# PE filler matmuls that keep the array busy at the MoE-to-attention hand-over and at the prefetch of the next batch

A Trainium2 kernel in raw Bass, reviewed for correctness before it was run.

## The reference

~~~python
import numpy as np
import jax
import jax.numpy as jnp
def _softmax(x, axis=-1):
    return jax.nn.softmax(x, axis=axis)
def _gelu(x):
    return jax.nn.gelu(x, approximate=True)
def _silu(x):
    return jax.nn.silu(x)
def _sigmoid(x):
    return jax.nn.sigmoid(x)
def _layernorm(x, axis=-1, eps=1e-05):
    m = jnp.mean(x, axis=axis, keepdims=True)
    v = jnp.var(x, axis=axis, keepdims=True)
    return (x - m) / jnp.sqrt(v + eps)
def _scatter_add(tgt, idx, src, axis=0):
    return tgt.at[idx].add(src)
def _segment_sum(src, seg, n):
    return jax.ops.segment_sum(src, seg, n)
kernel_name = 'mk_seq_postln_d2_jaxref_r4_633cd6'
def setup_inputs(seed: int=0):
    np.random.seed(seed)
    _w = jnp.asarray
    def _L0_attn_setup():
        import jax, jax.numpy as jnp
        import numpy as np
        DELTA_SCALE = 0.99
        DELTA_MIN = 0.01
        def _scan_combine(left, right):
            a_l, u_l = left
            a_r, u_r = right
            return (a_l * a_r, a_r * u_l + u_r)
        key = jax.random.key(seed)
        ks = jax.random.split(key, 6)
        B, S, Dm, N = (8, 1024, 256, 16)
        x = jax.random.normal(ks[0], (B, S, Dm), dtype=jnp.float32)
        A = jax.random.normal(ks[1], (N,), dtype=jnp.float32) * 0.1 - 1.0
        W_b = jax.random.normal(ks[2], (N, Dm), dtype=jnp.float32) / np.sqrt(Dm)
        b_b = jnp.zeros((N,), dtype=jnp.float32)
        W_c = jax.random.normal(ks[3], (Dm, N), dtype=jnp.float32) / np.sqrt(N)
        b_c = jnp.zeros((Dm,), dtype=jnp.float32)
        D = jnp.ones((Dm,), dtype=jnp.float32)
        W_t = jax.random.normal(ks[4], (1, Dm), dtype=jnp.float32) / np.sqrt(Dm)
        b_t = jnp.zeros((1,), dtype=jnp.float32)
        W_o = jax.random.normal(ks[5], (Dm, Dm), dtype=jnp.float32) / np.sqrt(Dm)
        b_o = jnp.zeros((Dm,), dtype=jnp.float32)
        return {'x': x, 'A': A, 'W_b': W_b, 'b_b': b_b, 'W_c': W_c, 'b_c': b_c, 'D': D, 'W_t': W_t, 'b_t': b_t, 'W_o': W_o, 'b_o': b_o}
    _L0_attn_in = _L0_attn_setup()
    def _L0_ffn_setup():
        import jax, jax.numpy as jnp
        import numpy as np
        E = 8
        D = 256
        H = 512
        TOP_K = 2
        key = jax.random.key(seed)
        k_x, k_g, k_w1, k_w2 = jax.random.split(key, 4)
        B, S = (4, 512)
        inp = {'input': jax.random.normal(k_x, (B, S, D), dtype=jnp.float32), 'Wg': jax.random.normal(k_g, (D, E), dtype=jnp.float32) * 0.02, 'W1': jax.random.normal(k_w1, (E, D, H), dtype=jnp.float32) * 0.02, 'b1': jnp.zeros((E, H), dtype=jnp.float32), 'W2': jax.random.normal(k_w2, (E, H, D), dtype=jnp.float32) * 0.02, 'b2': jnp.zeros((E, D), dtype=jnp.float32)}
        return inp
    _L0_ffn_in = _L0_ffn_setup()
    def _L1_attn_setup():
        import jax, jax.numpy as jnp
        import numpy as np
        D = 256
        H = 16
        DH = D // H
        key = jax.random.key(seed)
        ks = jax.random.split(key, 7)
        s = 0.02
        return {'z': jax.random.normal(ks[0], (8, 256, D), dtype=jnp.float32), 'ln_w': jnp.ones((D,), dtype=jnp.float32), 'ln_b': jnp.zeros((D,), dtype=jnp.float32), 'W_qkv': jax.random.normal(ks[1], (D, 3 * D), dtype=jnp.float32) * s, 'b_qkv': jnp.zeros((3 * D,), dtype=jnp.float32), 'W_proj': jax.random.normal(ks[2], (D, D), dtype=jnp.float32) * s, 'b_proj': jnp.zeros((D,), dtype=jnp.float32)}
    _L1_attn_in = _L1_attn_setup()
    def _L1_ffn_setup():
        import jax, jax.numpy as jnp
        import numpy as np
        BLOCK = 16
        _GRID = jnp.array([0.0, 0.5, 1.0, 1.5, 2.0, 3.0, 4.0, 6.0], dtype=jnp.float32)
        _MID = jnp.array([0.25, 0.75, 1.25, 1.75, 2.5, 3.5, 5.0], dtype=jnp.float32)
        def fp4_quant_dequant(x):
            shape = x.shape
            xb = x.reshape(shape[:-1] + (shape[-1] // BLOCK, BLOCK))
            scale = jnp.max(jnp.abs(xb), axis=-1, keepdims=True) / 6.0
            scale = jnp.maximum(scale, jnp.float32(1e-12))
            xn = xb / scale
            idx = jnp.searchsorted(_MID, jnp.abs(xn))
            q = _GRID[idx] * jnp.sign(xn) * scale
            return q.reshape(shape)
        def fp4_linear(x, w):
            xq = fp4_quant_dequant(x)
            wq = fp4_quant_dequant(w)
            return jnp.einsum('bsk,nk->bsn', xq, wq)
        key = jax.random.key(seed)
        k1, k2, k3, k4 = jax.random.split(key, 4)
        H, I = (256, 704)
        x = jax.random.normal(k1, (4, 1024, H), dtype=jnp.float32)
        w_gate = jax.random.normal(k2, (I, H), dtype=jnp.float32) * 0.02
        w_up = jax.random.normal(k3, (I, H), dtype=jnp.float32) * 0.02
        w_down = jax.random.normal(k4, (H, I), dtype=jnp.float32) * 0.02
        return {'x': x, 'w_gate': w_gate, 'w_up': w_up, 'w_down': w_down}
    _L1_ffn_in = _L1_ffn_setup()
    _d = {'L0_attn_x': _L0_attn_in['x'], 'L0_attn_A': _L0_attn_in['A'], 'L0_attn_W_b': _L0_attn_in['W_b'], 'L0_attn_b_b': _L0_attn_in['b_b'], 'L0_attn_W_c': _L0_attn_in['W_c'], 'L0_attn_b_c': _L0_attn_in['b_c'], 'L0_attn_D': _L0_attn_in['D'], 'L0_attn_W_t': _L0_attn_in['W_t'], 'L0_attn_b_t': _L0_attn_in['b_t'], 'L0_attn_W_o': _L0_attn_in['W_o'], 'L0_attn_b_o': _L0_attn_in['b_o'], 'L0_ffn_Wg': _L0_ffn_in['Wg'], 'L0_ffn_W1': _L0_ffn_in['W1'], 'L0_ffn_b1': _L0_ffn_in['b1'], 'L0_ffn_W2': _L0_ffn_in['W2'], 'L0_ffn_b2': _L0_ffn_in['b2'], 'L1_attn_ln_w': _L1_attn_in['ln_w'], 'L1_attn_ln_b': _L1_attn_in['ln_b'], 'L1_attn_W_qkv': _L1_attn_in['W_qkv'], 'L1_attn_b_qkv': _L1_attn_in['b_qkv'], 'L1_attn_W_proj': _L1_attn_in['W_proj'], 'L1_attn_b_proj': _L1_attn_in['b_proj'], 'L1_ffn_w_gate': _L1_ffn_in['w_gate'], 'L1_ffn_w_up': _L1_ffn_in['w_up'], 'L1_ffn_w_down': _L1_ffn_in['w_down']}
    _x0 = _d['L0_attn_x']
    _d['L0_attn_x'] = jax.random.normal(jax.random.fold_in(jax.random.key(seed), 1), (4, 1024, 256), dtype=_x0.dtype)
    del _x0
    return _d
def reference(L0_attn_x, L0_attn_A, L0_attn_W_b, L0_attn_b_b, L0_attn_W_c, L0_attn_b_c, L0_attn_D, L0_attn_W_t, L0_attn_b_t, L0_attn_W_o, L0_attn_b_o, L0_ffn_Wg, L0_ffn_W1, L0_ffn_b1, L0_ffn_W2, L0_ffn_b2, L1_attn_ln_w, L1_attn_ln_b, L1_attn_W_qkv, L1_attn_b_qkv, L1_attn_W_proj, L1_attn_b_proj, L1_ffn_w_gate, L1_ffn_w_up, L1_ffn_w_down):
    def _L0_attn_ref(x, A, W_b, b_b, W_c, b_c, D, W_t, b_t, W_o, b_o):
        import jax, jax.numpy as jnp
        import numpy as np
        DELTA_SCALE = 0.99
        DELTA_MIN = 0.01
        def _scan_combine(left, right):
            a_l, u_l = left
            a_r, u_r = right
            return (a_l * a_r, a_r * u_l + u_r)
        delta = jax.nn.sigmoid(jnp.einsum('bsd,od->bso', x, W_t) + b_t)
        delta = delta * DELTA_SCALE + DELTA_MIN
        Bu = jnp.einsum('bsd,nd->bsn', x, W_b) + b_b
        A_exp = jnp.exp(A[None, None, :] * delta)
        _, h = jax.lax.associative_scan(_scan_combine, (A_exp, Bu), axis=1)
        outputs = jnp.einsum('bsn,dn->bsd', h, W_c) + b_c
        y = outputs + x * D[None, None, :]
        y = jnp.einsum('bsd,od->bso', y, W_o) + b_o
        return y
    def _L0_ffn_ref(input, Wg, W1, b1, W2, b2):
        import jax, jax.numpy as jnp
        import numpy as np
        E = 8
        D = 256
        H = 512
        TOP_K = 2
        logits = jnp.einsum('bsd,de->bse', input, Wg)
        probs = jax.nn.softmax(logits, axis=-1)
        top_vals, top_idx = jax.lax.top_k(probs, TOP_K)
        top_vals = top_vals / jnp.sum(top_vals, axis=-1, keepdims=True)
        onehot = jax.nn.one_hot(top_idx, E, dtype=input.dtype)
        mask = jnp.sum(onehot, axis=2)
        scores = jnp.sum(onehot * top_vals[..., None], axis=2)
        xm = input[None] * jnp.moveaxis(mask, -1, 0)[..., None]
        h = jnp.einsum('ebsd,edh->ebsh', xm, W1) + b1[:, None, None, :]
        h = jax.nn.relu(h)
        y = jnp.einsum('ebsh,ehd->ebsd', h, W2) + b2[:, None, None, :]
        out = jnp.sum(y * jnp.moveaxis(scores, -1, 0)[..., None], axis=0)
        return out
    def _L1_attn_ref(z, ln_w, ln_b, W_qkv, b_qkv, W_proj, b_proj):
        import jax, jax.numpy as jnp
        import numpy as np
        D = 256
        H = 16
        DH = D // H
        b, n, d = z.shape
        mu = jnp.mean(z, axis=-1, keepdims=True)
        var = jnp.var(z, axis=-1, keepdims=True)
        zn = (z - mu) / jnp.sqrt(var + 1e-05) * ln_w + ln_b
        qkv = (zn @ W_qkv + b_qkv).reshape(b, n, 3, H, DH)
        q = qkv[:, :, 0].transpose(0, 2, 1, 3)
        k = qkv[:, :, 1].transpose(0, 2, 1, 3)
        v = qkv[:, :, 2].transpose(0, 2, 1, 3)
        scale = 1.0 / jnp.sqrt(jnp.asarray(DH, dtype=z.dtype))
        scores = jnp.einsum('bhqd,bhkd->bhqk', q, k) * scale
        attn = jax.nn.softmax(scores, axis=-1)
        msa = jnp.einsum('bhqk,bhkd->bhqd', attn, v)
        msa_cat = msa.transpose(0, 2, 1, 3).reshape(b, n, d)
        out = msa_cat @ W_proj + b_proj
        return z + out
    def _L1_ffn_ref(x, w_gate, w_up, w_down):
        import jax, jax.numpy as jnp
        import numpy as np
        BLOCK = 16
        _GRID = jnp.array([0.0, 0.5, 1.0, 1.5, 2.0, 3.0, 4.0, 6.0], dtype=jnp.float32)
        _MID = jnp.array([0.25, 0.75, 1.25, 1.75, 2.5, 3.5, 5.0], dtype=jnp.float32)
        def fp4_quant_dequant(x):
            shape = x.shape
            xb = x.reshape(shape[:-1] + (shape[-1] // BLOCK, BLOCK))
            scale = jnp.max(jnp.abs(xb), axis=-1, keepdims=True) / 6.0
            scale = jnp.maximum(scale, jnp.float32(1e-12))
            xn = xb / scale
            idx = jnp.searchsorted(_MID, jnp.abs(xn))
            q = _GRID[idx] * jnp.sign(xn) * scale
            return q.reshape(shape)
        def fp4_linear(x, w):
            xq = fp4_quant_dequant(x)
            wq = fp4_quant_dequant(w)
            return jnp.einsum('bsk,nk->bsn', xq, wq)
        gate = fp4_linear(x, w_gate)
        y = fp4_linear(x, w_up)
        h = jax.nn.silu(gate) * y
        return fp4_linear(h, w_down)
    x = L0_attn_x
    x = _layernorm(x + _L0_attn_ref(x, L0_attn_A, L0_attn_W_b, L0_attn_b_b, L0_attn_W_c, L0_attn_b_c, L0_attn_D, L0_attn_W_t, L0_attn_b_t, L0_attn_W_o, L0_attn_b_o), axis=-1)
    x = _layernorm(x + _L0_ffn_ref(x, L0_ffn_Wg, L0_ffn_W1, L0_ffn_b1, L0_ffn_W2, L0_ffn_b2), axis=-1)
    x = _layernorm(x + _L1_attn_ref(x, L1_attn_ln_w, L1_attn_ln_b, L1_attn_W_qkv, L1_attn_b_qkv, L1_attn_W_proj, L1_attn_b_proj), axis=-1)
    x = _layernorm(x + _L1_ffn_ref(x, L1_ffn_w_gate, L1_ffn_w_up, L1_ffn_w_down), axis=-1)
    return x
_drawn_inputs = setup_inputs
def setup_inputs(seed=0):
    import zlib
    import numpy as np
    out = dict(_drawn_inputs(seed))
    spreads = {'L0_attn_b_b': (0.0, 0.1),
     'L0_attn_b_c': (0.0, 0.1),
     'L0_attn_D': (1.0, 0.2),
     'L0_attn_b_o': (0.0, 0.1),
     'L0_ffn_b1': (0.0, 0.357),
     'L0_ffn_b2': (0.0, 0.1),
     'L1_attn_ln_w': (1.0, 0.6),
     'L1_attn_ln_b': (0.0, 0.8),
     'L1_attn_b_qkv': (0.0, 0.494),
     'L1_attn_b_proj': (0.0, 0.286)}
    factors = {'L1_attn_W_qkv': 5.798, 'L1_attn_W_proj': 3.19}
    for name, (base, spread) in spreads.items():
        noise = np.random.default_rng([zlib.crc32(name.encode()), seed]).standard_normal(out[name].shape)
        drawn = base * np.exp(spread * noise) if base else spread * noise
        out[name] = jnp.asarray(drawn.astype(out[name].dtype))
    for name, factor in factors.items():
        out[name] = (out[name] * factor).astype(out[name].dtype)
    return out
~~~

## The kernel before

This version passed the check below.

Parts that the change does not touch are left out, as marked.

~~~python
from contextlib import ExitStack
import numpy as np
import concourse.bass as bass
from concourse import mybir
F32 = mybir.dt.float32
F32R = mybir.dt.float32r
U32 = mybir.dt.uint32
ALU = mybir.AluOpType
ACT = mybir.ActivationFunctionType
AX = mybir.AxisListType
P = 128
B, S, D = 4, 1024, 256
N = 16
TT = S // P
DC = D // P
HALF = 512
QW = HALF // 2
NH = S // HALF
E, HID = 8, 512
HC = HID // P
HEADS, DH = 16, 16
NP = HEADS // 2
NB = 4
CH = P // DH
KT = S // P
STACK = 3 * DH
MROWS = STACK + 2
ROW = 64
LEAD, START = 14, 8
FETCH, UPPER = 2, 10
SOON, LATER = 1, 6
I = 704
IH = I // 2
BLK = 16
IC = (I + P - 1) // P
WP = 88
WT = I // WP
LN_EPS = 1e-5
STEP = float(2 ** 22 + 16)
FINE = 2.0 ** -22
UNDER = FINE * (1.0 - 2.0 ** -22)
FLOOR = 1.0 + 2.0 ** -18
BIG = 3.0e38
ST = 256
SA = ST // P
TILES = 2 * B * S // ST + E - 1
T2 = 2 * TT
NG = B * TT // T2
DW = D + E
COLS = TILES * SA
# ... lines 51 to 67 left out
def transformer(nc, xT, state_cols, WtT, WbT, Wc4, WoT, Dv, bo, sel, Wg, W1, b1, W2, b2, rev,
                lnw_d, lnb_d, Wqkv, bqkv_d, Wproj, bproj, w_gate, w_up, w_down, ident_d, out):
    ctx = ExitStack()
    with ctx:
        def sb(name, shape, dt=F32):
            return ctx.enter_context(nc.sbuf_tensor(name, shape, dt))
        def sem(name):
            return ctx.enter_context(nc.semaphore(name))
# ... lines 76 to 93 left out
        X = sb("X", [P, TT, D])
        XT = sb("XT", [P, DC, S])
# ... lines 96 to 153 left out
        V = sb("V", [P, KT, HEADS, 32])
        Pb = sb("Pb", [P, 2, 4, HALF])
        OT = sb("OT", [P, 4, S])
        MX = sb("MX", [P, 2, 2, TT, 2])
        NM = sb("NM", [P, 2, 2, TT // 2])
        NMs = sb("NMs", [P, 2, 2, TT // 2], F32R)
        MR = sb("MR", [2 * TT, 2, P], F32R)
# ... lines 161 to 187 left out
        GT = XT[:, 0, 0:HALF].rearrange("p (c o n) -> p c o n", c=DC, o=DC)
        HmT = XT[:, 1, 0:D].rearrange("p (o n) -> p o n", o=DC)
        Hm = XT[:, 1, D:2 * D]
        XN = Vf[:, 2 * S:4 * S].rearrange("p (t d) -> p t d", t=TT)
        Xin = XT[:, :, :].rearrange("p c s -> p (c s)").rearrange("p (t d) -> p t d", t=TT)
        Y1, Y2 = (v.rearrange("p (t d) -> p t d", t=TT) for v in (Qhf, Khf))
        R, ZN = Y1, Y2
        OP = OTf.rearrange("p (u n) -> p u n", u=NP)
        Ql = [OT[:, 3, :], Ql1[:, :]]
        Kl = [OT[:, 2, :], Kl1[:, :]]
        ON = [Pb[:, k, 0, 0:D] for k in range(2)]
        MT = XT
        XQ = Pf[0]
        OB = XQ.rearrange("p (t d) -> p t d", t=TT)
        XW = Pf[1][:, TT * D // 2:]
        XFh, XFl = Qs[:, 0:2, :], Qs[:, 2:4, :]
        XTH, XTL = Ks[:, 2:4, :], Qs[:, 2:4, :]
        SGb, Hb, qn_h, qm_h, HQ = (OTf[:, k * I:(k + 1) * I] for k in range(5))
        HT = Pf[1][:, 0:IC * P].rearrange("p (c n) -> p c n", c=IC)
        XM = [XW[:, 2 * D:4 * D], OTf[:, 5 * I:5 * I + 2 * D]]
# ... lines 208 to 210 left out
        PS = ctx.enter_context(nc.psum_tensor("PS", [P, 8, HALF], F32))
        def h_dram(name, shape):
            return nc.dram_tensor(name, shape, F32, kind="Internal").ap()
# ... lines 214 to 230 left out
        UN = 2 * TT
        NU = 2 * NP
        QT = TT // 2
        SLOTS = NU * UN + NU
        STK, KST = 16 * 12, 16 * 6
# ... lines 236 to 245 left out
        F = {k: Flow(sem("f_" + k), v) for k, v in flows.items()}
        CHAIN, AHEAD = 82, 13
        F["ahead"].per = AHEAD
        F["chain"].per = CHAIN
        C = {k: Count(sem("c_" + k)) for k in (
# ... lines 251 to 270 left out
        LAST = (NU * UN - UN - LEAD) // 2
# ... lines 272 to 286 left out
        WN = [Khf[0:WP, :].rearrange("p (t k) -> p t k", t=WT),
# ... lines 288 to 300 left out
        N_CONST, N_LATE = 16 * 10, 16 * 7
        N_TURNS = (4, 8, len(turns))
# ... lines 303 to 761 left out
        def _(pe):
# ... lines 763 to 773 left out
            for c in range(DC):
                ins = pe.matmul(PS[:, 5, 0:E], ones_sq[:, :], wg_sb[:, c, :], start=(c == 0), stop=(c == DC - 1))
            C["wgs"].inc(ins)
            pe.wait_ge(s_wq, 16 * B)
            for m, w in enumerate((wt_sb, wb_sb)):
                for h in range(NH):
                    for c in range(DC):
                        for b in range(B):
                            ins = pe.matmul(PS[32 * b:32 * b + 32, 2 * m + h, :], w[:, c, :],
                                            xTb[b][:, c, h * HALF:(h + 1) * HALF], start=(c == 0), stop=(c == DC - 1),
                                            skip_group_check=True)
            ins.then_inc(s_proT, 1)
            pe.wait_ge(C["hm"].sem, 1)
            for o in range(DC):
                ins = pe.transpose(PS[:, 6, o * P:(o + 1) * P], Hm[:, o * P:(o + 1) * P], ident[:, :])
            C["ht"].inc(ins)
            pe.wait_ge(C["gte"].sem, 1)
            pe.wait_ge(C["wgc"].sem, 1)
            for c in range(DC):
                for o in range(DC):
                    ins = pe.matmul(PS[:, 5, (c + 1) * E:(c + 2) * E], GT[:, c, o, :], wgc[:, o, :], start=(o == 0), stop=(o == DC - 1))
            C["gw"].inc(ins)
            pe.wait_ge(C["hte"].sem, 1)
            pe.wait_ge(C["gw"].sem, 2)
            for o in range(DC):
                ins = pe.matmul(PS[:, 5, 4 * E:5 * E], HmT[:, o, :], wgc[:, o, :], start=(o == 0), stop=(o == DC - 1))
            C["hw"].inc(ins)
            pe.wait_ge(C["hw"].sem, 2)
            pe.wait_ge(s_scan, 2)
            def state_out(h):
                b = h // 2
                if h >= 2:
                    pe.wait_ge(C["lc"].sem, h - 1)
                for q in range(4):
                    if h >= 2:
                        pe.wait_ge(C["xn"].sem, 4 * (h - 2) + q + 1)
                    t = 4 * (h % 2) + q
                    o = PS[:, t, 0:DW]
                    for c in range(DC):
                        pe.matmul(o, xTb[b][:, c, t * P:(t + 1) * P], Gm[:, c, :], start=(c == 0), stop=False)
                    C["l0"].inc(pe.matmul(o, hh_sb[:, t * P:(t + 1) * P], Hz[:, b, :], start=False, stop=True))
            def identities(n, bank):
                for _ in range(n):
                    pe.matmul(PS[:, bank, 0:P], ident[:, :], ident[:, :], start=True, stop=True)
            def warm(n, bank):
                for _ in range(n):
                    ins = pe.matmul(PS[:, bank, :], ident[:, :], wproj[:, :, :].rearrange("p c n -> p (c n)"), start=True, stop=True)
            def ranks(g):
                h = 4 + 2 * g
                pe.wait_ge(C["mk"].sem, g + 1)
                pe.wait_ge(C["xn"].sem, 4 * h + 2)
                pe.wait_ge(C["lc"].sem, h + 1)
                m2 = M2[:, :, :].rearrange("p e t -> p (e t)")
                pe.matmul(PS[:, 0, DW:DW + E * T2], below[:, :], m2, start=True, stop=True)
                C["rk"].inc(pe.matmul(PS[:, 1, DW:DW + E * T2], ones_sq[:, :], m2, start=True, stop=True))
            pe.wait_ge(s_late, N_LATE)
            for h in range(2 * B):
                if h == 6:
                    ranks(0)
                    pe.wait_ge(C["rd"].sem, 1)
                state_out(h)
            ranks(1)
            warm(14, 2)
            pe.wait_ge(C["lh"].sem, 1)
            for b in range(B):
                pe.wait_ge(C["ah"].sem, b + 1)
                for n in range(2 * TT):
                    ins = pe.matmul(PS[:, 3, 0:COLS], lowhot[b][:, n, :], highhot[b][:, n, :],
                                    start=(b == 0 and n == 0), stop=(b == B - 1 and n == 2 * TT - 1))
            C["ix"].inc(ins)
            def x_turn(k):
                pe.wait_ge(C[("xa", "xb", "xc")[k % 3]].sem, 16 * SA * (k // 3 + 1))
                if k:
                    pe.wait_ge(C["tl"].sem, k)
                for c in range(DC):
                    for a in range(SA):
                        ins = pe.transpose(PS[:, 0, c * ST + a * P:c * ST + (a + 1) * P], Xm[k % 3][:, a, c * P:(c + 1) * P], ident[:, :])
                C["tp"].inc(ins)
            def first_layer(k):
                pe.wait_ge(C["tl"].sem, k + 1)
                pe.wait_ge(C["wl"].sem, k + 1)
                for hc in range(HC):
                    if k >= 2:
                        pe.wait_ge(C["hr"].sem, HC * (k - 2) + hc // 2 * 2 + 2)
                    for c in range(DC):
                        for q, (w, x) in enumerate(((W1h, XTh), (W1h, XTl), (W1l, XTh))):
                            ins = pe.matmul(PS[:, 2 + 2 * (k % 2) + hc // 2, hc % 2 * ST:(hc % 2 + 1) * ST],
                                            w[k % 2][:, c, hc * P:(hc + 1) * P], x[k % 2][:, c, :],
                                            start=(c == 0 and q == 0), stop=(c == DC - 1 and q == 2))
                    C["hp"].inc(ins)
            def second_layer(k):
                pe.wait_ge(C["hr"].sem, HC * (k + 1))
                pe.wait_ge(C["w2a" if k % 2 == 0 else "w2b"].sem, 16 * (k // 2 + 1))
                if k >= 2:
                    pe.wait_ge(C["ye"].sem, k - 1)
                for a in range(SA):
                    for hc in range(HC):
                        ins = pe.matmul(PS[:, 6 + k % 2, a * D:(a + 1) * D], HTm[k % 2][:, hc, a * P:(a + 1) * P],
                                        W2t[k % 2][:, hc, :], start=(hc == 0), stop=(hc == HC - 1))
                    C["yp"].inc(ins)
            x_turn(0)
            for k in range(TILES):
                first_layer(k)
                if k + 1 < TILES:
                    x_turn(k + 1)
                if k:
                    second_layer(k - 1)
                if k in w_tile:
                    n = w_tile.index(k)
                    pe.wait_ge(s_wqn, 1 + sum(n >= m for m in N_TURNS))
                    if n:
                        pe.wait_ge(s_wev, n)
                        pe.wait_ge(s_wlo, min(n, len(low_turns)))
                    for p0, p1, at, src, w in turns[n][0]:
                        ins = pe.transpose(PS[p0:p1, 1, at:at + w], src, ident[0:w, 0:w])
                    ins.then_inc(s_wtr, 1)
            second_layer(TILES - 1)
            pe.wait_ge(s_wev, len(turns))
            pe.wait_ge(s_wlo, len(low_turns))
            pe.wait_ge(s_wqkv, 16)
            for j in range(3 * DC):
                for kc in range(DC):
                    ins = pe.matmul(PS[:, 1, j:j + 1], wqkv[:, kc, j * P:(j + 1) * P], lnb[:, kc:kc + 1],
                                    start=(kc == 0), stop=(kc == DC - 1))
            C["wb"].inc(ins)
            identities(130, 0)
            C["one"].wait(pe, 16 * 2 * 2)
            def turn(b, ahead):
                for u in range(4):
                    c, th = u // 2, u % 2
                    for q in range(4):
                        t = 4 * th + q
                        if c == 0:
                            F["zn"].wait(pe, b, t + 1, ahead)
                        ins = pe.transpose(PS[:, u, q * P:(q + 1) * P], ZN[:, t, c * P:(c + 1) * P], ident[:, :])
                        if not (c or ahead) and q < 3:
                            identities(1, 7)
                    F["trp"].inc(ins)
                    if not ahead:
                        identities(1, 7)
            def qk_unit(b, ahead, u):
                c, w, th = u // 4, (u % 4) // 2, u % 2
                if u >= 4:
                    F["qkv"].wait(pe, b, u - 3, ahead)
                o = PS[:, u % 4, :].rearrange("p (i q) -> p i q", q=P) if w else \
                    PS[:, u % 4, :].rearrange("p (c i q) -> p c i q", c=2, q=P)
                for kc in range(DC):
                    for q, (weight, x) in enumerate(((wqH, XTH), (wqL, XTH), (wqH, XTL))):
                        if w:
                            tokens = x[:, kc, th * HALF:(th + 1) * HALF].rearrange("p (i q) -> p i q", q=P)
                        else:
                            tokens = x[:, kc, :].rearrange("p (h i c q) -> p h c i q", h=2, i=2, c=2, q=P)[:, th, :, :, :]
                        ins = pe.matmul(o, weight[:, kc, w * D + c * P:w * D + (c + 1) * P], tokens,
                                        start=(kc == 0 and q == 0), stop=(kc == DC - 1 and q == 2))
                F["qkp"].inc(ins)
            def sequence(b, more):
                for u in range(4, 8):
                    qk_unit(b, 0, u)
                def values(t):
                    same = [k for k in range(t) if value_bank(k) == value_bank(t)]
                    if same:
                        F["vv"].wait(pe, b, same[-1] + 1)
                    for kc in range(DC):
                        for q, (weight, x) in enumerate(((wqH, XTH), (wqL, XTH), (wqH, XTL))):
                            ins = pe.matmul(PS[:, value_bank(t), 0:D], x[:, kc, t * P:(t + 1) * P], weight[:, kc, 2 * D:3 * D],
                                            start=(kc == 0 and q == 0), stop=(kc == DC - 1 and q == 2))
                    F["vp"].inc(ins)
                def score_max(n):
                    p, r = n // (2 * UN), n % (2 * UN)
                    t, kh, a = r // 4, r % 4 // 2, r % 2
                    if r == 0:
                        F[f"stk{p % NB}"].wait(pe, b, (p // NB + 1) * STK - (0 if p % NB else KST))
                    if n == 0:
                        F["kst"].wait(pe, b, KST)
                    i = unit_slot(n)
                    if slot_free(i):
                        F[slot_free(i)[0]].wait(pe, b, slot_free(i)[1])
                    rows = slice(ROW * a, ROW * a + STACK)
                    F["slp"].inc(pe.matmul(PS[:, slot_bank(i), :], Qs[rows, p % NB, t * P:(t + 1) * P],
                                           Ks[rows, p % NB, kh * HALF:(kh + 1) * HALF], start=True, stop=True))
                def turn_max(u):
                    i = turn_slot(u)
                    F["nms"].wait(pe, b, u + 1)
                    F[slot_free(i)[0]].wait(pe, b, slot_free(i)[1])
                    F["slp"].inc(pe.transpose(PS[0:2 * TT, slot_bank(i), 0:P],
                                              NMs[:, :, :, :].rearrange("p a k t -> p (a k t)").bitcast(F32), ident[:, :]))
                issued = [0]
                def maxima(upto):
                    while issued[0] < min(upto, NU * UN):
                        n = issued[0]
                        if n == UN + SOON:
                            turn_max(0)
                        if n >= 2 * UN + LATER and n % UN == LATER:
                            turn_max(n // UN - 1)
                        score_max(n)
                        issued[0] += 1
                def transposed_scores(n):
                    u, kt = n // KT, n % KT
                    p, qh = u // 2, u % 2
                    if kt == 0:
                        F[f"mrow{qh}"].wait(pe, b, 16 * 2 * (p + 1))
                    if n == 2 * KT * 2:
                        F["onr"].wait(pe, b, 16 * 4)
                    if n >= 2:
                        F["ex"].wait(pe, b, n - 1)
                    for a in (1, 0):
                        rows = slice(ROW * a, ROW * a + MROWS)
                        ins = pe.matmul(PS[:, 2 * (n % 2) + a, :], Ks[rows, p % NB, kt * P:(kt + 1) * P],
                                        Qs[rows, p % NB, qh * HALF:(qh + 1) * HALF], start=True, stop=True)
                    F["bp"].inc(ins)
                def weigh(n):
                    u, kt = n // KT, n % KT
                    p, qh = u // 2, u % 2
                    if kt == 0 and qh == 0 and p:
                        F["ov"].wait(pe, b, p)
                    F["ex"].wait(pe, b, n + 1)
                    for c in range(2):
                        for a in range(2):
                            j = 2 * a + c
                            ins = pe.matmul(PS[32 * j:32 * j + 32, 7, qh * QW:(qh + 1) * QW], V[:, kt, 2 * p + a, :],
                                            weights_of(n)[:, a, c * QW:(c + 1) * QW],
                                            start=(kt == 0), stop=(kt == KT - 1), skip_group_check=True)
                    F["pv"].inc(ins)
                def keep_warm(n, a=0):
                    for k in range(n):
                        at = ROW * ((a + k) % 2)
                        pe.matmul(PS[:, 3 if at else 7, :], Qs[at:at + STACK, 0, 0:P], Ks[at:at + STACK, 0, 0:HALF], start=True, stop=True)
                def fill(n):
                    for _ in range(n):
                        pe.matmul(PS[:, 7, :], Qs[0:STACK, 0, 0:P], Ks[0:STACK, 0, 0:HALF], start=True, stop=True)
                maxima(3)
                F["qkv"].wait(pe, b, 5)
                values(0)
                F["qkv"].wait(pe, b, 8)
                for t in range(1, 5):
                    maxima(3 * t + 3)
                    values(t)
                maxima(UN)
                for t in (5, 6):
                    values(t)
                maxima(UN + SOON)
                values(7)
                F["vv"].wait(pe, b, TT)
                keep_warm(2, 1)
                for n in range(SOON, START):
                    maxima(UN + n + 1)
                    keep_warm(3, (n + 1) % 2)
                F["vm"].wait(pe, b, 1)
                for n in range(NU * KT):
                    if n == LAST + 2:
                        turn_max(NU - 1)
                    maxima(ahead_of(n) + 1)
                    if n < 2:
                        fill(2)
                    transposed_scores(n)
                    for k in range(ahead_of(n) + 2, ahead_of(n + 1) + 1):
                        maxima(k)
                        if n < 2:
                            fill(2)
                    if n < 2:
                        continue
                    if n == 2 or n % (2 * KT) != 2:
                        if n > 3 and n % (2 * KT) == 3:
                            weigh(n - 3)
                        weigh(n - 2)
                for n in range(NU * KT - 2, NU * KT):
                    weigh(n)
                F["ov"].wait(pe, b, NP)
                def heads_turn(i):
                    if i >= 2:
                        F["on"].wait(pe, b, 2 * i - 2)
                    for p in range(NP):
                        ins = pe.transpose(PS[:, 2 * (i % 2) + p // 4, p % 4 * P:(p % 4 + 1) * P],
                                           OP[:, p, i * P:(i + 1) * P], ident[:, :])
                    F["op"].inc(ins)
                def project(n):
                    F["mt"].wait(pe, b, n + 1)
                    if n >= 2:
                        F["rr"].wait(pe, b, n - 1)
                    o = PS[:, 6 + n % 2, 0:D]
                    for c in range(DC):
                        ins = pe.matmul(o, MT[:, c, n * P:(n + 1) * P], wproj[:, c, :], start=(c == 0), stop=(c == DC - 1))
                    F["pr"].inc(ins)
                heads_turn(0)
                for n in range(TT):
                    if n % 2 == 0 and n + 2 < TT:
                        heads_turn(n // 2 + 1)
                    F["on"].wait(pe, b, n + 1)
                    if n >= 2:
                        F["mt"].wait(pe, b, n - 1)
                    for c in range(DC):
                        ins = pe.transpose(PS[:, 4 + n % 2, c * P:(c + 1) * P], ON[n % 2][:, c * P:(c + 1) * P], ident[:, :])
                    F["mp"].inc(ins)
                    if n:
                        project(n - 1)
                project(TT - 1)
                identities(20, 3)
                XQv = XQ.rearrange("p (t d) -> p t d", t=TT)
                def x_tile_turn(t, bank, at):
                    if t < 4:
                        F["xq"].wait(pe, b, t // 2 + 1)
                    else:
                        F["xp"].wait(pe, b, t // 2 - 1)
                    for c in range(DC):
                        ins = pe.transpose(PS[:, bank, at + c * P:at + (c + 1) * P], XQv[:, t, c * P:(c + 1) * P], ident[:, :])
                    return ins
                def gate_up(t):
                    if t:
                        F["hh"].wait(pe, b, t)
                    F["xlo"].wait(pe, b, max(1, t))
                    for w, (wh, wl) in enumerate(((wgT, wgL), (wuT, wuL))):
                        for a in range(2):
                            for c in range(DC):
                                for q, (x, m) in enumerate(((XFh, wh), (XFh, wl), (XFl, wh))):
                                    ins = pe.matmul(PS[:, 2 * w + a, 0:IH], x[:, c, t * P:(t + 1) * P], m[:, c, a * IH:(a + 1) * IH],
                                                    start=(c == 0 and q == 0), stop=(c == DC - 1 and q == 2))
                    F["gup"].inc(ins)
                def down(t):
                    F["htv"].wait(pe, b, t + 1)
                    if t >= 2:
                        F["dr"].wait(pe, b, t - 1)
                    for c in range(IC):
                        k = min(P, I - c * P)
                        ins = pe.matmul(PS[:, 6 + t % 2, 0:D], HT[0:k, c, :], wdT[0:k, c, :],
                                        start=(c == 0), stop=(c == IC - 1))
                    F["dp"].inc(ins)
                x_tile_turn(0, 4, 0)
                F["trp"].inc(x_tile_turn(1, 4, D))
                identities(5, 3)
                gate_up(0)
                identities(8, 7)
                F["trp"].inc(x_tile_turn(2, 5, 0))
                identities(8, 7)
                for t in range(TT):
                    if t + 1 < TT:
                        gate_up(t + 1)
                    elif more:
                        F["hh"].wait(pe, b, TT)
                        turn(b, 1)
                    if t:
                        down(t - 1)
                    F["hq"].wait(pe, b, t + 1)
                    if t + 2 < TT:
                        F["xlo"].wait(pe, b, t + 2)
                    for c in range(IC):
                        k = min(P, I - c * P)
                        ins = pe.transpose(PS[0:k, 4 + c // 4, (c % 4) * P:(c % 4 + 1) * P], HQ[:, c * P:c * P + k], ident[:, :])
                    if t + 3 < TT:
                        ins = x_tile_turn(t + 3, 5, D)
                    F["htp"].inc(ins)
                if more:
                    F["xtl"].wait(pe, b, 4, 1)
                    qk_unit(b, 1, 0)
                down(TT - 1)
                if more:
                    for u in (1, 2, 3):
                        qk_unit(b, 1, u)
            turn(0, 0)
            identities(8, 7)
            C["ql"].wait(pe, 1)
            F["xtl"].wait(pe, 0, 4)
            for u in range(4):
                qk_unit(0, 0, u)
            for b in range(B - 1):
                sequence(b, True)
            sequence(B - 1, False)
        @block.vector
        def _(dve):
            cnt = [0]
            def pro(ins):
                cnt[0] += 1
                ins.then_inc(s_pro, 1)
                dve.wait_ge(s_pro, cnt[0])
            dve.wait_ge(s_const, N_CONST)
            pro(dve.memset(ones_sq[:, :], 1.0))
            pro(dve.tensor_scalar(cols[:, 6:7], cols[:, 1:2], -1.0, None, ALU.mult))
            for c in range(DC):
                pro(dve.tensor_scalar(Gm[:, c, 0:D], wo_sb[:, c, :], cols[:, 4 + c:5 + c], None, ALU.mult))
                pro(dve.tensor_tensor(Gm[:, c, c * P:(c + 1) * P], Gm[:, c, c * P:(c + 1) * P], ident[:, :], ALU.add))
            pro(dve.memset(Hz[:, :, :], 0.0))
            dve.wait_ge(C["hm"].sem, 1)
            for b in range(B):
                ins = dve.tensor_copy(Hz[32 * b:32 * b + 32, b, 0:D], Hm[32 * b:32 * b + 32, :])
            pro(ins)
            dve.wait_ge(C["wgs"].sem, 1)
            for c in range(DC):
                ins = dve.scalar_tensor_tensor(wgc[:, c, :], PS[:, 5, 0:E], -1.0 / D, wg_sb[:, c, :], ALU.mult, ALU.add)
            C["wgc"].inc(ins)
            dve.wait_ge(s_proA, 1)
            pro(dve.tensor_scalar(aa[:, :], aa[:, :], 1.0, None, ALU.add))
            pro(dve.reciprocal(aa[:, :], aa[:, :]))
            pro(dve.tensor_scalar(aa[:, :], aa[:, :], 0.99, 0.01, ALU.mult, ALU.add))
            dve.sem_inc(s_scan, 1)
            pro(dve.tensor_tensor_scan(below[:, :], ones_sq[:, :], ident[:, :], 0.0, ALU.mult, ALU.add))
            pro(dve.tensor_tensor(below[:, :], below[:, :], ident[:, :], ALU.subtract))
            pro(dve.tensor_scalar(below[:, :], below[:, :], -1.0, None, ALU.add))
            pro(dve.tensor_tensor_scan(lane[:, :], ones_sq[:, :], ones_sq[:, :], -1.0, ALU.mult, ALU.add))
            pro(dve.tensor_scalar(bounds[:, :], lane[:, 0:S * B // ST], float(ST), None, ALU.mult))
            pro(dve.tensor_reduce(token[:, 0:1], below[:, :], AX.X, ALU.add))
            pro(dve.tensor_scalar(token[:, 0:1], token[:, 0:1], -1.0, -1.0, ALU.mult, ALU.add))
            pro(dve.tensor_scalar(token[:, 1:B * TT], lane[:, 1:B * TT], float(P), token[:, 0:1], ALU.mult, ALU.add))
            pro(dve.memset(keep[:, :], 1.0))
            pro(dve.memset(keep[:, :].rearrange("p (e t) -> p e t", t=T2)[:, :, 0], 0.0))
            pro(dve.memset(count[:, :], 0.0))
            dve.wait_ge(s_proA, 3)
            pro(dve.tensor_tensor_scan(hh_sb, aa[:, :], bu[:, :], cols[:, 3:4], ALU.mult, ALU.add))
            dve.sem_inc(s_scan, 1)
            def norm(h):
                for q in range(4):
                    dve.wait_ge(C["l0"].sem, 4 * h + q + 1)
                    ins = dve.bn_stats(st[:, q, :], PS[:, 4 * (h % 2) + q, 0:D])
                pro(ins)
                for q in range(4):
                    ins = dve.bn_aggr(mv[:, q, :], st[:, q, :])
                pro(ins)
                C["ve"].inc(dve.tensor_scalar(ve[:, 0, 0:4], mv[:, 0:4, 1], LN_EPS, None, ALU.add))
                C["lc"].inc(dve.tensor_copy(rt[:, 0, 4 * (h % 4):4 * (h % 4) + 4, :], PS[:, 4 * (h % 2):4 * (h % 2) + 4, D:DW]))
                dve.wait_ge(C["rs"].sem, 2 * h + 2)
                r = rsA[:, 4 * (h % 4):4 * (h % 4) + 4]
                pro(dve.tensor_tensor(yt[:, 0, 0:4], y0[:, 0, 0:4], y0[:, 0, 0:4], ALU.mult))
                pro(dve.tensor_tensor(yt[:, 0, 0:4], yt[:, 0, 0:4], ve[:, 0, 0:4], ALU.mult))
                pro(dve.tensor_scalar(yt[:, 0, 0:4], yt[:, 0, 0:4], -0.5, 1.5, ALU.mult, ALU.add))
                pro(dve.tensor_tensor(r, yt[:, 0, 0:4], y0[:, 0, 0:4], ALU.mult))
                C["nm"].inc(dve.scalar_tensor_tensor(nmA[:, 4 * (h % 4):4 * (h % 4) + 4], mv[:, 0:4, 0], -1.0, r, ALU.mult, ALU.mult))
            a = lambda k: rt[:, k, :, :]
            one = lambda k: r1[:, k, :]
            bc = lambda k: r1[:, k, :].unsqueeze(2).to_broadcast([P, T2, E])
            rv = rev_sb[:, 0, :].unsqueeze(1).to_broadcast([P, T2, E])
            et = lambda v: v[:, :].rearrange("p (e t) -> p e t", t=T2)
            def choose(g):
                dve.wait_ge(C["lc"].sem, 4 * (g + 1))
                for k in range(2):
                    L = a(0) if k == 0 else a(3)
                    pro(dve.tensor_reduce(one(k), L, AX.X, ALU.max))
                    pro(dve.tensor_tensor(a(1), L, bc(k), ALU.is_equal))
                    pro(dve.tensor_tensor(a(1), a(1), rv, ALU.mult))
                    pro(dve.tensor_reduce(one(2 + k), a(1), AX.X, ALU.max))
                    pro(dve.tensor_tensor(a(4 + k), a(1), bc(2 + k), ALU.is_equal))
                    if k == 0:
                        pro(dve.tensor_scalar(a(2), a(4), -BIG, None, ALU.mult))
                        pro(dve.tensor_tensor(a(3), a(0), a(2), ALU.add))
                C["mk"].inc(dve.tensor_tensor(M2[:, :, :].rearrange("p e t -> p t e"), a(4), a(5), ALU.add))
                pro(dve.tensor_tensor(one(4), one(1), one(0), ALU.subtract))
                C["df"].inc(dve.tensor_tensor(one(4), one(4), rsA[:, :], ALU.mult))
            def place(g):
                dve.wait_ge(C["rk"].sem, g + 1)
                pro(dve.tensor_tensor_scan(run[:, :], keep[:, :], PS[:, 1, DW:DW + E * T2], 0.0, ALU.mult, ALU.add))
                C["rd"].inc(dve.tensor_tensor(rank[:, :], PS[:, 0, DW:DW + E * T2], run[:, :], ALU.add))
                dve.wait_ge(C["rd"].sem, g + 1)
                pro(dve.tensor_tensor(et(rank), et(rank), count[:, :].unsqueeze(2).to_broadcast([P, E, T2]), ALU.add))
                pro(dve.tensor_tensor(count[:, :], count[:, :], et(run)[:, :, T2 - 1], ALU.add))
                for k in range(2):
                    pro(dve.tensor_tensor(pick[:, k, :, :], et(rank).rearrange("p e t -> p t e"), a(4 + k), ALU.mult))
                bb = slice(2 * g, 2 * g + 2)
                for k in range(2):
                    pro(dve.tensor_copy(which[:, bb, k, :], one(2 + k).rearrange("p (b t) -> p b t", t=TT)))
                    pro(dve.tensor_reduce(posr[:, bb, k, :], pick[:, k, :, :].rearrange("p (b t) e -> p b t e", t=TT), AX.X, ALU.add))
                pro(dve.tensor_copy(lowi[:, bb, :, :], posr[:, bb, :, :]))
                pro(dve.tensor_scalar(lowi[:, bb, :, :], lowi[:, bb, :, :], P - 1, None, ALU.bitwise_and))
                pro(dve.tensor_copy(low[:, bb, :, :], lowi[:, bb, :, :]))
                if g == 0:
                    dve.sem_inc(C["lw"].sem, 1)
                    C["lw"].seen += 1
            def weights(g):
                dve.wait_ge(C["ee"].sem, g + 1)
                bb = slice(2 * g, 2 * g + 2)
                w = lambda k: one(k).rearrange("p (b t) -> p b t", t=TT)
                pro(dve.tensor_scalar(one(6), one(5), 1.0, None, ALU.add))
                pro(dve.reciprocal(sv[:, bb, 0, :], w(6)))
                pro(dve.tensor_tensor(sv[:, bb, 1, :], w(5), sv[:, bb, 0, :], ALU.mult))
            def low_hot(b):
                for k in range(2):
                    for t in range(TT):
                        ins = dve.tensor_scalar(lowhot[b][:, k * TT + t, :], lane[:, :], low[:, b, k, t:t + 1],
                                                token[:, b * TT + t:b * TT + t + 1], ALU.is_equal, ALU.mult)
                pro(ins)
            def high_hot(b):
                n = 2 * TT
                if b >= 2:
                    C[f"mid{b % 2}"].wait(dve, 16 * B // 2)
                C["ah"].inc(dve.tensor_tensor(highhot[b], lane[:, 0:COLS].unsqueeze(1).to_broadcast([P, n, COLS]),
                                              high[:, b, :, :].rearrange("p k t -> p (k t)").unsqueeze(2).to_broadcast([P, n, COLS]),
                                              ALU.is_equal))
            for h in range(4):
# ... lines 1258 to 1625 left out
def kernel(L0_attn_x, L0_attn_A, L0_attn_W_b, L0_attn_b_b, L0_attn_W_c, L0_attn_b_c, L0_attn_D, L0_attn_W_t,
# ... lines 1627 to 1634 left out
    pad = lambda a: np.tile(np.concatenate([np.broadcast_to(f(a), (N,)), zeros(N)]), B)
    first = np.tile(np.concatenate([zeros(N), np.ones(N, np.float32)]), B)
    arrays = dict(
# ... lines 1638 to 1651 left out
        rev=np.tile(np.arange(E, 0, -1, dtype=np.float32), (P, TT)),
# ... lines 1653 to 1665 left out
    handles = {k: nc.dram_tensor(k, v.shape, F32, kind="ExternalInput").ap() for k, v in arrays.items()}
    out = nc.dram_tensor("out", (B * S, D), F32, kind="ExternalOutput").ap()
# ... lines 1668 to 1671 left out
~~~

## The change

The change keeps the PE array active across waits so that its clock does not fall back before the attention matmuls. Narrow 128-column identity products are replaced by fewer 512-column products of `ident` with `wproj`, at about the same array time before the first attention batch and somewhat more after `turn(0, 0)`. One more wide filler is placed near the end of each batch's FP4 FFN, where PE waits for the split, transposed activations of the next batch. The filler results are never read.

~~~diff
--- before.py
+++ after.py
@@ -895,9 +895,9 @@
                 for kc in range(DC):
                     ins = pe.matmul(PS[:, 1, j:j + 1], wqkv[:, kc, j * P:(j + 1) * P], lnb[:, kc:kc + 1],
                                     start=(kc == 0), stop=(kc == DC - 1))
             C["wb"].inc(ins)
-            identities(130, 0)
+            warm(32, 0)
             C["one"].wait(pe, 16 * 2 * 2)
             def turn(b, ahead):
                 for u in range(4):
                     c, th = u // 2, u % 2
@@ -1121,16 +1121,17 @@
                     if t + 3 < TT:
                         ins = x_tile_turn(t + 3, 5, D)
                     F["htp"].inc(ins)
                 if more:
+                    warm(1, 3)
                     F["xtl"].wait(pe, b, 4, 1)
                     qk_unit(b, 1, 0)
                 down(TT - 1)
                 if more:
                     for u in (1, 2, 3):
                         qk_unit(b, 1, u)
             turn(0, 0)
-            identities(8, 7)
+            warm(3, 7)
             C["ql"].wait(pe, 1)
             F["xtl"].wait(pe, 0, 4)
             for u in range(4):
                 qk_unit(0, 0, u)
~~~

## The check

The check is the build for the chip, then a run in the instruction-level simulator with its race detector on. The run must end, and the outputs must be finite and agree with the reference within bounds. The ways it can end:

A. it passes
B. a data race: two accesses to the same memory (SBUF, PSUM or DRAM) that nothing orders, a PSUM bank conflict among them
C. a semaphore race: a wait that different increments can meet, or an increment or clear that is not ordered with a wait and can change what the wait sees
D. deadlock or hang: instructions wait on each other for ever, whether the build finds the cycle, the simulator stops, or the run times out
E. NaN or inf turns up in an output or on the way
F. wrong values: finite, but they differ from the reference by more than the check allows
G. a read of memory that was never written or still holds another tile's data, or an access out of bounds
H. the build refuses the kernel: no space, an operand or instruction that the hardware rules do not allow, or a check of the builder such as low-precision accumulation
I. the chip stops the program with an error

## The review, before the run

The three edits add no increment and remove no wait, so every semaphore total is unchanged. What changes is which PSUM bytes PE overwrites, and when.

**`warm(32, 0)`, bank 0.** The filler now covers all 512 columns instead of 128.
- The last readers of bank 0 are the evacuations of `x_turn(TILES - 1)`. `first_layer(k)` waits `C["tl"].sem, k + 1`, and its operands `XTh` and `XTl` both come from that bank. At k = 38 every read has therefore finished.
- The next writer is `turn(0, 0)`, on PE itself and in order.
- 32 × 512 columns against 130 × 128 is about the same work. Safe.

**`warm(3, 7)`, bank 7.** `TILES` is 39, so the last MoE tile in bank 7 is k = 37.
- PE has passed `C["one"].wait(pe, 16 * 2 * 2)` and the `zn` waits. These appear to lie downstream of all MoE output and so of its evacuation.
- `turn(0, 0)` already wrote bank 7 with `identities(1, 7)`. Widening to columns 128–511 adds only the rest of the same tile's evacuated output.
- The next use of bank 7 comes later on PE. Probably safe.

**Operands.** `ident` and `wproj` are the pair already used by `warm(14, 2)` after `s_late`. `project` needs `wproj` unchanged in every batch. The shape is 2 × 256 = 512 fp32 columns, exactly one bank. There is no new dtype, no build limit and no unwritten read.

**`warm(1, 3)`, bank 3.** This place deserves the least trust. Trace t = 7 with `more` true:
1. PE waits `F["hh"].wait(pe, b, TT)`, then runs `turn(b, 1)`. That writes `PS[:, u, ...]` for u = 0..3, so bank 3 now holds the transposed next-batch activations for c = 1, th = 1.
2. `down(6)` waits `htv` 7 and `dr` 5, both about earlier tiles.
3. PE waits `hq` 8, which concerns the quantised hidden row of tile 7, and transposes it into banks 4 and 5.
4. `warm(1, 3)` overwrites all of bank 3 with `start=True`.
5. Only then comes `F["xtl"].wait(pe, b, 4, 1)`, the wait showing that all four banks were split into `XTH` and `XTL`.

The reader of bank 3 waits for `trp`, which orders it after the transpose. Nothing visible orders it before the filler. In the old code the first PE write to these banks was `qk_unit(b, 1, 0)`, behind the `xtl` wait.

The only escape is that the engine incrementing `hq` for tile 7 has already finished every read of bank 3. That code is left out. The shape of the PE program argues against it: qk work is placed after the `hq` transposes and still needs its own `xtl` wait, and u = 3 is naturally the last bank evacuated. The non-ahead path puts its filler between `turn(0, 0)` and `xtl` in bank 7, not in bank 3.

If the evacuation is late, it reads the `wproj` product instead of the activations. This would recur in batches 0, 1 and 2, where `more` is true. The Trainium skill's page "PSUM — Partial Sum Buffer" says a PE write and another engine's read of one bank and quadrant must be synchronised, since the hardware does not arbitrate. The race detector should report this before the final comparison could show wrong values.

**Other risks.** Accumulation state is harmless: the later writers of banks 0, 3 and 7 start their own groups. The values stay finite. No wait depends on the fillers, so no deadlock follows.

Chances: A 0.16, B 0.75, C 0.01, D 0.01, E 0.01, F 0.04, G 0.01, H 0.01, I 0.00

Forecast: B

## The result

The version failed with a data race.

~~~text
PsumBankConflict: PSUM bank conflict (core 0): PE WRITE(PS) and the earlier Activation READ(PS) both use PSUM bank 3, partitions 0-31, and nothing orders them: the earlier instruction is Activation instruction #585 and engine PE is only synchronized with Activation instructions through #581. Two engines may not access one 2048-byte PSUM bank within the same 32-partition quadrant at the same time, reads included and whether or not their bytes overlap (here partitions 0-127 on Activation and 0-127 on PE): the bank is one single-ported RAM per partition and the hardware does not arbitrate. On trn2 the NEFF runs to completion and NRT reports TRAINIUM_NC_ERROR_TYPE_PSUM_COLLISION (NRT_EXEC_COMPLETED_WITH_ERR, code 1004), a colliding read can return corrupted data and a colliding Activation or DVE write is mostly dropped; measured for every pairing of a PE write, an Activation read or write and a DVE read or write in one block, clean across quadrants and across banks. Order the two with a semaphore wait, or put them on different banks. (neuron-cc's scheduler fences such pairs, in a pass concourse does not run; Tile serializes the accesses to each PSUM bank.)
Prior Instruction I-4100 : ACT Activation wait:S[f_trp]>=10 out=[dt.float32r@Ks_set+3584:[[4096, 128], [1, 512]]] in=[dt.float32@PS_set+1536:[[4096, 128], [1, 512]], 0, 1, 0] func=ActivationFunctionType.Copy  update:S[f_xt]++1
Current Instruction I-10593 :  PE Matmult out=[dt.float32@PS_set+1536:[[4096, 128], [1, 512]]] in=[dt.float32@wproj_set:[[512, 128], [1, 512]], dt.float32@ident_set:[[128, 128], [1, 128]]] start_tensor_calc=True stop_tensor_calc=True tile_size=(128, 128) tile_position=(0, 0) 
~~~

## The repair

A later version passed the same check. Against the failing version:

~~~diff
--- before.py
+++ after.py
@@ -1116,19 +1116,18 @@
                     if t + 2 < TT:
                         F["xlo"].wait(pe, b, t + 2)
                     for c in range(IC):
                         k = min(P, I - c * P)
                         ins = pe.transpose(PS[0:k, 4 + c // 4, (c % 4) * P:(c % 4 + 1) * P], HQ[:, c * P:c * P + k], ident[:, :])
                     if t + 3 < TT:
                         ins = x_tile_turn(t + 3, 5, D)
                     F["htp"].inc(ins)
                 if more:
-                    warm(1, 3)
                     F["xtl"].wait(pe, b, 4, 1)
                     qk_unit(b, 1, 0)
                 down(TT - 1)
                 if more:
                     for u in (1, 2, 3):
                         qk_unit(b, 1, u)
             turn(0, 0)
             warm(3, 7)
             C["ql"].wait(pe, 1)
~~~

## Why

The fault is the added line `warm(1, 3)`, placed before `F["xtl"].wait(pe, b, 4, 1)`. The helper `warm` writes `PS[:, bank, :]`, so this is a 512-column PE write over the whole of bank 3.

At that moment bank 3 may still hold live data. In the last FFN trip, t = 7, with `more` true, PE runs `turn(b, 1)`. For u = 3 that call transposes four 128-column pieces of `ZN` into bank 3 and increments `trp`. PE then goes through:
1. `down(6)`, which waits for `htv` and `dr`;
2. the `hq` wait;
3. six transposes into banks 4 and 5.

None of these visibly says that bank 3 has been read. The filler follows, and the `xtl` wait comes only after it.

The tool message fits this exactly.
- **The write.** It is a Matmult of `wproj` and `ident` at `PS_set+1536`. 1536 is 3 × 512, so this is the filler in bank 3.
- **The read.** It is an Activation Copy of the same 512 columns into `Ks_set+3584`. A row of `Ks` is 4096 elements, and 3584 is 3 × 1024 + 512. That is the second half of the second chunk of `XTH`, which is what u = 3 (c = 1, th = 1) feeds.
- **The trip.** The read waits for `S[f_trp]>=10`. The increments shown count out as 4 in `turn(0, 0)`, 2 from `x_tile_turn(1, 4, D)` and `x_tile_turn(2, 5, 0)`, then 4 in `turn(0, 1)`. The tenth belongs to u = 3 at the end of batch 0.

The `trp` wait puts the read after the transpose. Nothing puts the filler after the read. The tool says PE is synchronised with Activation through #581, while the read is #585. The read is called earlier, so in the simulated order it came first; the missing order is what is reported.

The repair deletes `warm(1, 3)` and changes nothing else. This is a cure. Bank 3 then has no PE write between `turn(b, 1)` and `qk_unit(b, 1, 3)`, which stands behind the `xtl` wait and behind the `htv` wait in `down(TT - 1)`. That is how the passing version before the change was built. The price is that the filler is gone; its effect on the array clock is not shown.

`warm(32, 0)` and `warm(3, 7)` are kept in the passing version, so neither caused the failure.

Another bank at the same point would not plainly help. Banks 0 to 3 hold the turned activations, and banks 4 and 5 the transposes just issued. Bank 6 holds the product of `down(6)`. Bank 7 holds the product of `down(5)`, whose `dr` PE awaits only in `down(TT - 1)`. Placing the filler after the `xtl` wait looks sound if that count covers every read of bank 3, but it was not run.

Three points stay open. The Activation program and `Flow` are left out, so which increments carry PE through #581 is not visible. Whether another engine also reads bank 3 there is not shown. The same lines run in batches 1 and 2, but the one conflict reported is in batch 0.

## On a chip

Yes, it could do harm wherever the two accesses meet: the Trainium skill's page "PSUM — Partial Sum Buffer" says a PE write and a ScalarE read in one bank and quadrant at once are not arbitrated, raise PSUM_COLLISION with status 1004, and can return wrong data to the reader. By the code, a filler that landed before the copy would also replace the next batch's activations with `wproj` values. How often the two would meet on a chip is not shown.

## The review in hindsight

The review named the line and the mechanism, and its letter was right. The deciding step was asking which wait releases bank 3: "Only then comes `F["xtl"].wait(pe, b, 4, 1)`". It listed each wait that PE passes between `turn(b, 1)` and the filler, and found that each concerns other data. It also named a way out, that the engine incrementing `hq` had already finished its bank-3 reads; it called this the only one, though reads placed ahead of an `htv` or `dr` increment would have been another. It argued against that from the order of the PE program, since the evacuation code is left out. The message shows that no such way out held: PE was synchronised only through #581.

One small flaw: "the first PE write to these banks was `qk_unit(b, 1, 0)`" holds for the group of four banks, but that call writes bank 0. The first later write of bank 3 is `qk_unit(b, 1, 3)`, behind the `htv` wait of `down(TT - 1)` as well. The old version's pass therefore does not by itself prove that `xtl` alone covers bank 3. The forecast did not depend on it.

## What to carry to other kernels

A filler matmul whose result nobody reads is still a PSUM write, and needs the same ordering as a real one. When one is put in front of a wait, find every earlier read or write of its bank by another engine and, for each, a wait already passed that covers it; a wait further down does not count. The wait that starts a reader gives order in one direction only, so a later overwrite needs an order coming back, such as a wait that covers the read. If every bank is occupied at that point, the filler has to move behind a wait that releases its bank, or go.
